# A change to a kernel

A Trainium2 kernel in Tile for eight cores. Each change is traced through the code before it is run; then its result is given, and at the end why.

## The inputs

From the reference program:

~~~python
kernel_name = 'mk_prb_d1_jaxref_r8_e028c8'
~~~

The reference program's inputs, by name, type and shape, before any split over the cores:

~~~text
L0_attn_x: bfloat16 [2, 1024, 128]
L0_attn_W: bfloat16 [128, 256]
L0_attn_b: bfloat16 [256]
L0_attn_gamma: bfloat16 [128]
L0_attn_beta: bfloat16 [128]
L0_ffn_g1: bfloat16 [128]
L0_ffn_g2: bfloat16 [128]
L0_ffn_w_down: bfloat16 [128, 64]
L0_ffn_wq: bfloat16 [64, 64]
L0_ffn_wk: bfloat16 [64, 64]
L0_ffn_wv: bfloat16 [64, 64]
L0_ffn_w_up: bfloat16 [64, 128]
L0_ffn_router_w: bfloat16 [128, 8]
L0_ffn_w1: bfloat16 [8, 128, 256]
L0_ffn_w2: bfloat16 [8, 256, 128]
L0_ffn_w3: bfloat16 [8, 128, 256]
~~~

## The kernel

This version passes the check below.

~~~python
import math
import numpy as np
import ml_dtypes
import concourse.bass as bass
from concourse import mybir
from concourse.replica_groups import get_dma_mask_from_physical
from concourse.libnrt import PhysicalAddress, logical_to_physical_core_id
DT = mybir.dt
ALU = mybir.AluOpType
ACTF = mybir.ActivationFunctionType
AX = mybir.AxisListType
F32, F32R, BF, FH = DT.float32, DT.float32r, DT.bfloat16, DT.float16
S, D, L, H, E, FF = 1024, 128, 64, 16, 8, 256
OFF = 68.0
NS = 32
BIG = 3.0e38
def input_shard_spec():
    return {"L0_attn_x": ("core_a", None, None)}
def _consts():
    bf = ml_dtypes.bfloat16
    p = np.arange(128)
    c0 = (1.0 + 1e-5) ** -0.5
    cen = (np.eye(128) - 1.0 / 128) * c0
    rowmask = (p[:, None] // 16 == np.arange(8)[None, :]).astype(np.float32)
    sel = np.zeros((128, 128), np.float32)
    for h in range(16):
        for e in range(2):
            for d in range(4):
                sel[4 * h + d, 8 * h + 4 * e + d] = 1
    pos = np.arange(S, dtype=np.float32)
    inv = (1.0 / np.float32(10000.0) ** (np.arange(0, 4, 2, dtype=np.float32) / np.float32(4))).astype(np.float32)
    ang = (pos[:, None] * inv[None, :]).astype(np.float32).astype(np.float64)
    co, si = np.cos(ang), np.sin(ang)
    tab = np.stack([co[:, 0], co[:, 0], co[:, 1], co[:, 1], -si[:, 0], si[:, 0], -si[:, 1], si[:, 1]], -1)
    tabk = tab.reshape(8, 128, 8).transpose(1, 0, 2).reshape(128, 64)
    par = (p[:, None] // 16 % 2 == np.arange(2)[None, :]).astype(np.float32)
    f32c = np.concatenate([cen, rowmask, tabk, np.eye(128), par], 1).astype(np.float32)
    hfc = np.eye(128).astype(np.float16).view(bf)
    bfc = np.concatenate([np.eye(128).astype(bf), sel.astype(bf), hfc], 1)
    jf, jb = [], []
    k = np.arange(128)
    i32 = np.arange(32)
    for j in range(4):
        own = tab.reshape(256, 4, 8)[:, j].reshape(2, 128, 8).transpose(1, 0, 2).reshape(128, 16) * 0.5
        m01 = np.where(k[:, None] <= 4 * i32[None, :] + j, BIG, 0.0)
        jf.append(np.concatenate([own, m01, m01 / BIG], 1))
        smask = np.where(np.arange(512)[None, :] <= 4 * p[:, None] + j, 0.0, -1e30)
        jb.append(smask)
    return f32c, bfc, np.stack(jf).astype(np.float32), np.stack(jb).astype(bf)
def kernel(tc, ins, outs):
    nc = tc.nc
    Pool, PE, DVE, ACT = mybir.EngineType.Pool, mybir.EngineType.PE, mybir.EngineType.DVE, mybir.EngineType.Activation
    V, A, G, T, Y = nc.vector, nc.scalar, nc.gpsimd, nc.tensor, nc.sync
    f32c_n, bfc_n, jf_n, jb_n = _consts()
    f32c_d = nc.inline_tensor(f32c_n, name="c_f32")
    bfc_d = nc.inline_tensor(bfc_n, name="c_bf")
    jf_d = nc.inline_tensor(jf_n, name="c_jf")
    jb_d = nc.inline_tensor(jb_n, name="c_jb")
    x = ins["L0_attn_x"]
    out = outs[0]
    g = lambda n: ins["L0_ffn_" + n]
    a_ = lambda n: ins["L0_attn_" + n]
    with tc.sbuf_pool(name="sb", bufs=1) as sb, tc.sbuf_pool(name="pp", bufs=5) as pp, \
            tc.psum_pool(name="ps", bufs=2) as ps:
        def st(shape, dt=F32, name=None):
            return sb.tile(shape, dt, name=name)
        def psS(dt=F32):
            return ps.tile([128, 1024 if dt == F32 else 2048], dt, name="psS" + str(dt), tag="S")
        def psM(dt=F32):
            return ps.tile([128, 512 if dt == F32 else 1024], dt, name="psM" + str(dt), tag="M")
        ev = st([128, 2, 2, 4, 128], BF, "ev")
        mine = [st([128, 128], BF, "mine%d" % u) for u in range(2)]
        xt = st([128, 8, 128], BF, "xt")
        xo = st([128, 2, 128], BF, "xo")
        cen = st([128, 128], F32, "cen")
        fc = st([128, 202], F32, "fc")
        bc = st([128, 384], BF, "bc")
        jf = st([128, 80], F32, "jf")
        jb = st([128, 512], BF, "jb")
        wd = st([128, 64], BF, "wd")
        g1 = st([128, 1], BF, "g1")
        g2 = st([128, 1], BF, "g2")
        wraw = st([64, 2, 64], BF, "wraw")
        wvr = st([64, 64], BF, "wvr")
        gw = st([128, 256], BF, "gw")
        bcol = st([128, 2], BF, "bcol")
        gam = st([128, 128], BF, "gam")
        bet = st([128, 128], BF, "bet")
        wup = st([64, 128], BF, "wup")
        rw = st([128, 8], BF, "rw")
        w1 = st([128, E, FF], BF, "w1")
        w3 = st([128, E, FF], BF, "w3")
        w2 = st([128, E, 2, 128], BF, "w2")
        xv = x[0].rearrange("(c p) d -> p c d", p=128)
        pid_g = G.partition_id()
        j_g = pid_g % 4
        G.dma_start(out=xo[:], in_=x[0].rearrange("(c p j) d -> p c j d", p=128, j=4)[:, :, bass.ds(j_g, 1), :].rearrange("p c o d -> p c (o d)"))
        G.dma_start(out=jf[:], in_=jf_d[bass.ds(j_g, 1)].rearrange("o p f -> p (o f)"))
        G.dma_start(out=jb[:], in_=jb_d[bass.ds(j_g, 1)].rearrange("o p f -> p (o f)"))
        warm = st([128, 512], BF, "warm")
        onesf = st([128, 1], F32, "onesf")
        dmy = st([128, 1], F32, "dmy")
        V.memset(onesf[:], 1.0)
        A.activation(dmy[:], onesf[:], ACTF.Exp)
        Y.dma_start(out=wd[:], in_=g("w_down")[:, :])
        Y.dma_start(out=cen[:], in_=f32c_d[:, 0:128])
        Y.dma_start(out=xt[:, 0:4, :], in_=xv[:, 0:4, :])
        Y.dma_start(out=wraw[:, 0, :], in_=g("wk")[:, :])
        Y.dma_start(out=wraw[:, 1, :], in_=g("wq")[:, :])
        Y.dma_start(out=wvr[:], in_=g("wv")[:, :])
        Y.dma_start(out=fc[:], in_=f32c_d[:, 128:330])
        A.dma_start(out=g1[:], in_=g("g1").rearrange("(p o) -> p o", o=1))
        A.dma_start(out=bc[:], in_=bfc_d[:, :])
        A.dma_start(out=xt[:, 4:8, :], in_=xv[:, 4:8, :])
        j_v = V.partition_id() % 4
        rmask = fc[:, 0:8]
        tabk = fc[:, 8:72].rearrange("p (c f) -> p c f", c=8)
        idf = fc[:, 72:200]
        pmask = fc[:, 200:202]
        hc = bc[:, 256:384].bitcast(FH)
        idb = bc[:, 0:128]
        sel = bc[0:64, 128:256]
        tabq = jf[:, 0:16].rearrange("p (c f) -> p c f", c=2)
        m01 = jf[:, 16:48]
        mk1 = jf[:, 48:80]
        vaug = st([128, 8, 16, 36], F32R, "vaug")
        kslot = st([128, 8, 16, 16], FH, "kslot")
        qslot = st([128, 2, 16, 16], FH, "qslot")
        mhalf = st([128, 10, 1], F32, "mhalf")
        def rsq(o_, i_, eps):
            n = i_.free_size()
            (G if eps == 128e-5 else V).tensor_scalar(out=o_, in0=i_, scalar1=eps, scalar2=None, op0=ALU.add)
            G.tensor_tensor(out=o_, in0=o_, in1=mhalf[:, 0:n, :] if len(o_.shape) == 3 else mhalf[:, 0:n, 0], op=ALU.pow)
        st6 = st([128, 10, 6], F32, "st6")
        mv = st([128, 10, 2], F32, "mv")
        r2 = st([128, 10, 1], F32, "r2")
        rr = st([128, 10, 1], F32, "rr")
        xT = st([128, 10, 128], BF, "xT")
        src = lambda c: xo[:, c, :] if c < 2 else xt[:, c - 2, :]
        def stats(c0, c1):
            for c in range(c0, c1):
                V.bn_stats(out=st6[:, c, :], in_=src(c))
                V.bn_aggr(out=mv[:, c, :], in_=st6[:, c, :])
        def x_transpose(c0, c1, eng):
            pt = psM(BF)
            for c in range(c0, c1):
                T.transpose(pt[:, (c - c0) * 128:(c - c0 + 1) * 128], src(c), idb)
            o_, i_ = xT[:, c0:c1, :], pt[:, 0:128 * (c1 - c0)].rearrange("p (c t) -> p c t", t=128)
            (A.copy(o_, i_) if eng is A else V.tensor_copy(o_, i_))
        def pw2(c0, c1):
            rsq(r2[:, c0:c1], mv[:, c0:c1, 1:2], 1e-10 / (1 + 1e-5))
        wdf = st([128, 64], F32, "wdf")
        g1f = st([128, 1], F32, "g1f")
        wdh = st([64, 128], FH, "wdh")
        wdl = st([64, 128], FH, "wdl")
        whi = st([128, 5, 64], FH, "whi")
        wlo = st([128, 5, 64], FH, "wlo")
        def rope_mul(psk, pss, tb, n, nm):
            kA = st([128, n, 16, 4], F32, nm + "A")
            kB = st([128, n, 16, 4], F32, nm + "B")
            bcst = lambda ap: ap.unsqueeze(2).to_broadcast([128, n, 16, 4])
            V.tensor_tensor(out=kA[:], in0=psk, in1=bcst(tb[:, :, 0:4]), op=ALU.mult)
            V.tensor_tensor(out=kB[:], in0=pss, in1=bcst(tb[:, :, 4:8]), op=ALU.mult)
            return kA, kB
        def rope_add(ab):
            V.tensor_tensor(out=ab[0][:], in0=ab[0][:], in1=ab[1][:], op=ALU.add)
            return ab[0]
        tk = st([128, 8, 8], F32, "tk")
        tq = st([128, 2, 8], F32, "tq")
        KT = st([128, 2, 1024], FH, "KT")
        def kv_mm(c0, c1, alloc):
            pk = alloc()
            n = c1 - c0
            pkv = pk[:, 0:256 * n].rearrange("p (c f) -> p c f", c=n)
            for c in range(c0, c1):
                o_ = pkv[:, c - c0, 0:192].rearrange("p (s f) -> p s f", s=3)
                T.matmul(o_, lhsT=xT[:, 2 + c, :], rhs=whi[:, 0::2, :], start=True, stop=False)
                T.matmul(o_, lhsT=xT[:, 2 + c, :], rhs=wlo[:, 0::2, :], start=False, stop=True)
            return pkv[:, :, 0:192].rearrange("p c (s h d) -> p c s h d", s=3, h=16)
        def k_mul(pkv, c0, c1):
            n = c1 - c0
            V.tensor_tensor(out=tk[:, c0:c1], in0=tabk[:, c0:c1], in1=r2[:, 2 + c0:2 + c1].to_broadcast([128, n, 8]), op=ALU.mult)
            ab = rope_mul(pkv[:, :, 0], pkv[:, :, 1], tk[:, c0:c1, :], n, "k%d" % c0)
            return rope_add(ab), c0, c1
        def k_hi(kk, eng=None):
            rk, c0, c1 = kk
            n = c1 - c0
            ks_ = kslot[:, c0:c1].rearrange("p c h s -> p (c h) s")
            rk_ = rk[:].rearrange("p c h d -> p (c h) d")
            o_, i_ = ks_[:, :, 0:8].rearrange("p x (t d) -> p x t d", t=2), rk_.unsqueeze(2).to_broadcast([128, n * 16, 2, 4])
            A.copy(o_, i_) if eng is A else V.tensor_copy(o_, i_)
            return ks_, rk_
        def k_lo(kk):
            ks_, rk_ = kk
            V.tensor_tensor(out=ks_[:, :, 8:12], in0=rk_, in1=ks_[:, :, 0:4], op=ALU.subtract)
        def k_trans(c0, c1):
            n = c1 - c0
            pt = psM(FH)
            for gg in range(2):
                for u in range(n):
                    T.transpose(pt[:, (gg * n + u) * 128:(gg * n + u + 1) * 128],
                                kslot[:, c0 + u, 8 * gg:8 * gg + 8, :].rearrange("p h s -> p (h s)"), hc)
            return pt[:, 0:256 * n].rearrange("p (a t) -> p a t", a=2)
        def k_evac(pt, c0, c1):
            V.tensor_copy(KT[:, :, c0 * 128:c1 * 128], pt)
        def v_mul(pkv, c0, c1):
            n = c1 - c0
            rv = st([128, n, 16, 4], F32, "rv%d" % c0)
            V.tensor_tensor(out=rv[:], in0=pkv[:, :, 2], in1=r2[:, 2 + c0:2 + c1, :].unsqueeze(3).to_broadcast([128, n, 16, 4]), op=ALU.mult)
            return rv, c0, c1
        def v_put(vv):
            rv, c0, c1 = vv
            va = vaug[:, c0:c1].rearrange("p c h e -> p (c h) e")
            rv_ = rv[:].rearrange("p c h d -> p (c h) d")
            G.tensor_copy(va[:, :, 0:4], rv_)
            G.tensor_tensor(out=va[:, :, 4:8], in0=rv_, in1=va[:, :, 0:4].bitcast(F32), op=ALU.subtract)
        def q_mm(u):
            pq = psM()
            o_ = pq[:, 0:128].rearrange("p (s f) -> p s f", s=2)
            T.matmul(o_, lhsT=xT[:, u, :], rhs=whi[:, 1:4:2, :], start=True, stop=False)
            T.matmul(o_, lhsT=xT[:, u, :], rhs=wlo[:, 1:4:2, :], start=False, stop=True)
            return pq[:, 0:128].rearrange("p (c s h d) -> p c s h d", c=1, s=2, h=16)
        def q_mul(pqv, u):
            V.tensor_tensor(out=tq[:, u:u + 1], in0=tabq[:, u:u + 1], in1=r2[:, u:u + 1].to_broadcast([128, 1, 8]), op=ALU.mult)
            return rope_add(rope_mul(pqv[:, :, 0], pqv[:, :, 1], tq[:, u:u + 1], 1, "q%d" % u)), u
        def q_hi(qq, eng=None):
            rq, u = qq
            qs_ = qslot[:, u]
            rq_ = rq[:, 0]
            o_, i_ = qs_.rearrange("p x (t d) -> p x t d", d=4)[:, :, 0:3:2, :], rq_.unsqueeze(2).to_broadcast([128, 16, 2, 4])
            A.copy(o_, i_) if eng is A else V.tensor_copy(o_, i_)
            return qs_, rq_
        def q_lo(qq):
            qs_, rq_ = qq
            V.tensor_tensor(out=qs_[:, :, 4:8], in0=rq_, in1=qs_[:, :, 0:4], op=ALU.subtract)
        qT = st([128, 2, 2, 128], FH, "qT")
        def q_trans(u):
            pt = psM(FH)
            for gg in range(2):
                T.transpose(pt[:, gg * 128:(gg + 1) * 128], qslot[:, u, 8 * gg:8 * gg + 8, :].rearrange("p h s -> p (h s)"), hc)
            return pt[:, 0:256]
        def q_evac(u, pts, eng=None):
            o_ = qT[:, u].rearrange("p a b -> p (a b)")
            A.copy(o_, pts) if eng is A else V.tensor_copy(o_, pts)
        qm = [[st([128, 2, 128], FH, "qm%d%d" % (u, i)) for i in range(2)] for u in range(2)]
        qxt = st([128, 128], FH, "qxt")
        def q_mask(u, pts):
            V.tensor_scalar(out=qm[u][0][:].rearrange("p a t -> p (a t)"), in0=pts[0], scalar1=pmask[:, 0:1], scalar2=None, op0=ALU.mult)
            A.activation(qm[u][1][:].rearrange("p a t -> p (a t)"), pts[1], ACTF.Copy, scale=pmask[:, 1:2])
        ksd = st([128, 2, 8, NS], FH, "ksd")
        mxs = st([128, 2, 16], F32, "mxs")
        def sample_mm(u):
            p1 = psM()
            for gg in range(2):
                o_ = p1[:, gg * 8 * NS:(gg + 1) * 8 * NS]
                T.matmul(o_, lhsT=qT[:, u, gg, :], rhs=ksd[:, gg].rearrange("p h k -> p (h k)"), start=True, stop=(u == 1))
                if u == 0:
                    T.matmul(o_.rearrange("p (h k) -> p h k", h=8), lhsT=idb,
                             rhs=jb[:, 0:NS].unsqueeze(1).to_broadcast([128, 8, NS]), start=False, stop=True)
            return p1
        def sample_max(u, p1):
            V.tensor_reduce(out=mxs[:, u, :], in_=p1[:, 0:16 * NS].rearrange("p (h k) -> p h k", h=16), axis=AX.X, op=ALU.max)
            V.tensor_scalar(out=qslot[:, u, :, 12:13], in0=mxs[:, u, :].unsqueeze(2), scalar1=-1.0, scalar2=-OFF, op0=ALU.mult, op1=ALU.add)
        xn = st([128, 8, 128], BF, "xn")
        xnT = st([128, 1024], BF, "xnT")
        xnf = st([128, 8, 128], F32, "xnf")
        xno = st([128, 2, 128], F32, "xno")
        bh = st([128, 3], F32, "bh")
        th = st([128, 1024], F32, "th")
        gv = st([128, 1024], F32, "gv")
        tkk = st([128, 1024], F32, "tkk")
        ga = st([128, 1024], F32, "ga")
        gb = st([128, 1024], F32, "gb")
        hs = st([128, 1024], F32, "hs")
        ho = st([128, 256], F32, "ho")
        base = st([128, 2, 128], F32, "base")
        yy = st([128, 2, 128], F32, "yy")
        mvy = st([128, 2, 2], F32, "mvy")
        sty = st([128, 2, 6], F32, "sty")
        ry = st([128, 2, 1], F32, "ry")
        wup8 = st([128, 128], F32, "wup8")
        g2s = st([128, 1], F32, "g2s")
        wr = st([128, 8], F32, "wr")
        def xn_(c0, c1):
            n = c1 - c0
            bc_ = lambda ap: ap.to_broadcast([128, n, 128])
            G.tensor_tensor(out=xnf[:, c0:c1, :], in0=xt[:, c0:c1, :], in1=bc_(mv[:, 2 + c0:2 + c1, 0:1]), op=ALU.subtract)
            G.tensor_tensor(out=xn[:, c0:c1, :], in0=xnf[:, c0:c1, :], in1=bc_(rr[:, 2 + c0:2 + c1, :]), op=ALU.mult)
        def xn_trans(k):
            pt = psM(BF)
            for c in range(4):
                T.transpose(pt[:, c * 128:(c + 1) * 128], xn[:, 4 * k + c, :], idb)
            return pt
        def xn_evac(k, pt):
            V.tensor_copy(xnT[:, k * 512:(k + 1) * 512], pt[:, 0:512])
        def proj(k, w):
            p_ = ps.tile([128, 512], F32, name="ph", tag="O") if w == 0 else psM()
            T.matmul(p_[:], lhsT=gw[:, w * 128:(w + 1) * 128], rhs=xnT[:, k * 512:(k + 1) * 512], start=True, stop=True)
            return p_
        def gate_h(k, ph):
            sl_ = slice(k * 512, (k + 1) * 512)
            A.activation(th[:, sl_], ph[:], ACTF.Tanh, scale=0.5, bias=bh[:, 0:1])
            G.tensor_scalar(out=th[:, sl_], in0=th[:, sl_], scalar1=0.5, scalar2=0.5, op0=ALU.mult, op1=ALU.add)
        def gate_k(k, pk_):
            sl_ = slice(k * 512, (k + 1) * 512)
            A.activation(tkk[:, sl_], pk_[:], ACTF.Tanh, scale=0.5, bias=bh[:, 1:2])
            G.tensor_scalar(out=ga[:, sl_], in0=tkk[:, sl_], scalar1=-0.5, scalar2=0.5, op0=ALU.mult, op1=ALU.add)
            if k == 1:
                G.tensor_scalar(out=tkk[:, sl_], in0=tkk[:, sl_], scalar1=-0.5, scalar2=-0.5, op0=ALU.mult, op1=ALU.add)
        def gval(k, ph):
            sl_ = slice(k * 512, (k + 1) * 512)
            V.scalar_tensor_tensor(out=gv[:, sl_], in0=ph[:], scalar=bh[:, 2:3], in1=th[:, sl_], op0=ALU.add, op1=ALU.max)
        def scan(i):
            sq = slice(i * 256, i * 256 + 256)
            if i < 2:
                V.scalar_tensor_tensor(out=gb[:, sq], in0=ga[:, sq], scalar=-1.0, in1=gv[:, sq], op0=ALU.add, op1=ALU.mult)
            else:
                G.tensor_tensor(out=gb[:, sq], in0=tkk[:, sq], in1=gv[:, sq], op=ALU.mult)
            V.tensor_tensor_scan(out=hs[:, sq], data0=ga[:, sq], data1=gb[:, sq],
                                 initial=0.0 if i == 0 else hs[:, sq.start - 1:sq.start], op0=ALU.mult, op1=ALU.add)
        def fill(pk1):
            kt1 = k_trans(1, 3)
            k_evac(kt1, 1, 3)
            xp = psM(BF)
            for c in range(6, 10):
                T.transpose(xp[:, (c - 6) * 128:(c - 5) * 128], src(c), idb)
            stats(5, 8)
            pw2(5, 7)
            yield
            V.tensor_copy(xT[:, 6:10, :], xp[:, 0:512].rearrange("p (c t) -> p c t", t=128))
            stats(8, 10)
            pw2(7, 10)
            rsq(rr[:], mv[:, :, 1:2], 1e-5)
            yield
            pk3 = kv_mm(3, 5, psM)
            yield
            k3 = k_mul(pk3, 3, 5)
            v3 = v_mul(pk3, 3, 5)
            k_lo(k_hi(k3))
            v_put(v3)
            pk5 = kv_mm(5, 7, psM)
            yield
            kt3 = k_trans(3, 5)
            k5 = k_mul(pk5, 5, 7)
            v5 = v_mul(pk5, 5, 7)
            v_put(v5)
            yield
            k_evac(kt3, 3, 5)
            k_lo(k_hi(k5))
            pk7 = kv_mm(7, 8, psM)
            xn_(0, 4)
            yield
            kt5 = k_trans(5, 7)
            k7 = k_mul(pk7, 7, 8)
            v7 = v_mul(pk7, 7, 8)
            v_put(v7)
            yield
            k_evac(kt5, 5, 7)
            k_lo(k_hi(k7))
            pq0 = q_mm(0)
            xn_(4, 8)
            yield
            kt7 = k_trans(7, 8)
            q0 = q_mul(pq0, 0)
            q_lo(q_hi(q0))
            yield
            k_evac(kt7, 7, 8)
            for c in range(2):
                V.tensor_scalar(out=xno[:, c, :], in0=xo[:, c, :], scalar1=mv[:, c, 0:1], scalar2=rr[:, c, :], op0=ALU.subtract, op1=ALU.mult)
            xp0 = xn_trans(0)
            yield
            qt0 = q_trans(0)
            xn_evac(0, xp0)
            yield
            q_evac(0, qt0)
            xp1 = xn_trans(1)
            ph = proj(0, 0)
            yield
            p1 = sample_mm(0)
            xn_evac(1, xp1)
            gate_h(0, ph)
            pk_ = proj(0, 1)
            yield
            sample_max(0, p1)
            gate_k(0, pk_)
            pw8 = psM()
            T.matmul(pw8[:, 0:128], lhsT=sel, rhs=wup[:], start=True, stop=True)
            yield
            V.tensor_copy(wup8[:], pw8[:, 0:128])
            qt0 = [q_trans(0), q_trans(0)]
            gval(0, ph)
            yield
            q_mask(0, qt0)
            ph = proj(1, 0)
            scan(0)
            yield
            gate_h(1, ph)
            pk_ = proj(1, 1)
            scan(1)
            yield
            gate_k(1, pk_)
            yield
            gval(1, ph)
            yield
            G.tensor_tensor(out=bx[:], in0=xo[:], in1=bet[:].unsqueeze(1).to_broadcast([128, 2, 128]), op=ALU.add)
            scan(2)
            yield
            scan(3)
            yield
            V.tensor_copy(ho[:].unsqueeze(2), hs[:].rearrange("p (i j) -> p i j", j=4)[:, :, bass.ds(j_v, 1)])
            pt = psM()
            for u in range(2):
                T.transpose(pt[:, u * 128:(u + 1) * 128], ho[:, u * 128:(u + 1) * 128], idf)
            yield
            V.tensor_tensor(out=yy[:], in0=xno[:], in1=pt[:, 0:256].rearrange("p (u d) -> p u d", u=2), op=ALU.subtract)
            for _ in range(12):
                yield
            for u in range(2):
                V.bn_stats(out=sty[:, u, :], in_=yy[:, u, :])
            for u in range(2):
                V.bn_aggr(out=mvy[:, u, :], in_=sty[:, u, :])
            rsq(ry[:], mvy[:, :, 1:2], 1e-6)
            for u in range(2):
                V.tensor_scalar(out=base[:, u, :], in0=yy[:, u, :], scalar1=mvy[:, u, 0:1], scalar2=ry[:, u, :], op0=ALU.subtract, op1=ALU.mult)
            G.tensor_tensor(out=base[:], in0=base[:], in1=gam[:].unsqueeze(1).to_broadcast([128, 2, 128]), op=ALU.mult)
            G.tensor_tensor(out=base[:], in0=base[:], in1=bx[:], op=ALU.add)
            yield
        def attention(us, fillers, started):
            todo = []
            for u in us:
                for b in range(4 * (u + 1)):
                    lo = max(0, 32 * b - 128 * u)
                    todo += [(u, b, lo, 128 - lo, c) for c in range(2)]
            N = len(todo)
            first = {u: min(t for t in range(N) if todo[t][0] == u) for u in us}
            last = {u: max(t for t in range(N) if todo[t][0] == u) for u in us}
            po, spt, Pt = {}, {}, {}
            def S_(t):
                u, b, lo, n, c = todo[t]
                spt[t] = s_ps = psS()
                for i in range(4):
                    for k in range(2):
                        gg, par = divmod(i, 2)
                        r0 = 32 * (2 * c + k)
                        T.matmul(s_ps[:, k * 512 + i * n:k * 512 + (i + 1) * n],
                                 lhsT=KT[r0:r0 + 32, gg, b * 128:(b + 1) * 128],
                                 rhs=qm[u][par][r0:r0 + 32, gg, lo:128], start=True, stop=True)
            def E_(t):
                u, b, lo, n, c = todo[t]
                Pt[t] = P = pp.tile([128, 2, 4, n], F32R, name="P", tag="P")
                A.activation(P[:].rearrange("p a h i -> p a (h i)"),
                             spt[t][:].rearrange("p (a c) -> p a c", a=2)[:, :, 0:4 * n], ACTF.Exp)
            def M_(t):
                u, b, lo, n, c = todo[t]
                if b >= 4 * u:
                    v = Pt[t][:, :, :, 0:32].rearrange("p a h i -> p (a h) i")
                    if True:
                        V.tensor_tensor(out=v, in0=v.bitcast(F32), in1=m01.unsqueeze(1).to_broadcast([128, 8, 32]), op=ALU.min)
                    else:
                        G.tensor_tensor(out=v, in0=v.bitcast(F32), in1=mk1.unsqueeze(1).to_broadcast([128, 8, 32]), op=ALU.mult)
            def PV_(t):
                u, b, lo, n, c = todo[t]
                if t == first[u]:
                    po[u] = ps.tile([36, 4, 128], F32, name="po%d" % u, tag="O")
                for k in range(2):
                    for i in range(4):
                        gg, par = divmod(i, 2)
                        h = 8 * gg + 2 * (2 * c + k) + par
                        gq, p_ = divmod(h, 4)
                        w0 = 36 * h - 9 * p_
                        T.matmul(po[u][:, gq, lo:128], lhsT=vaug[:, b].rearrange("p h e -> p (h e)")[:, w0:w0 + 36],
                                 rhs=Pt[t][:, k, i, :], start=(t == first[u] and k == 0 and i == 0), stop=(t == last[u] and k == 1 and i == 3), skip_group_check=True)
                if t == last[u]:
                    started(u, po[u])
            for t in range(N + 2):
                if t == 18:
                    yield
                if t < N:
                    S_(t)
                    E_(t)
                if 1 <= t <= N:
                    M_(t - 1)
                for f in fillers[1:]:
                    next(f, None)
                if t >= 2:
                    PV_(t - 2)
                if t == N and fillers:
                    hp = ps.tile([128, 512], F32, name="hp", tag="O")
                    for q in range(2):
                        T.matmul(hp[:], lhsT=warm[:, 0:128], rhs=warm[:], start=True, stop=True)
                for f in list(fillers):
                    next(f, None)
        xa = st([128, 2, 128], F32, "xa")
        xaT = st([128, 2, 128], F32, "xaT")
        ts = st([128, 2, 128], BF, "ts")
        tT = st([128, 2, 128], BF, "tT")
        ss = st([128, 2, 1], F32, "ss")
        r3 = st([128, 2, 1], F32, "r3")
        jnk = st([128, 2, 128], F32, "jnk")
        gate = st([128, 2, 8], F32, "gate")
        acc = st([128, 2, 2, 128], F32, "acc")
        lg = st([128, 2, 8], F32, "lg")
        m8 = st([128, 2, 8], F32, "m8")
        nb_ = st([128, 2, 1], F32, "nb")
        gs = st([128, 2, 2], F32, "gs")
        oT = st([36, 2, 4, 128], F32, "oT")
        rl = st([128, 2, 16, 1], F32, "rl")
        on = st([128, 2, 16, 8], F32, "on")
        onT = st([128, 2, 128], F32, "onT")
        gsx = st([128, 2, 128], BF, "gsx")
        gts = st([128, 2, 128], BF, "gts")
        bx = st([128, 2, 128], F32, "bx")
        okj = st([128, 16], F32, "okj")
        ones16 = st([128, 16], F32, "ones16")
        cnt = st([128, 2], F32, "cnt")
        oki = st([1, 2], DT.int32, "oki")
        def chain(u, po, check):
            A.copy(oT[:, u], po[:])
            yield
            pt = psM()
            for gq in range(4):
                T.transpose(pt[:, gq * 36:(gq + 1) * 36], oT[:, u, gq, :], idf[0:36, 0:36])
            yield
            ptv = pt[:, 0:144].rearrange("p (h e) -> p h e", h=16)
            V.reciprocal(rl[:, u], ptv[:, :, 8:9])
            V.tensor_tensor(out=on[:, u], in0=ptv[:, :, 0:8], in1=rl[:, u].to_broadcast([128, 16, 8]), op=ALU.mult)
            yield
            pt2 = psM()
            T.transpose(pt2[:, 0:128], on[:, u].rearrange("p h e -> p (h e)"), idf)
            yield
            V.tensor_copy(onT[:, u], pt2[:, 0:128])
            yield
            pu = psM()
            if u == 0:
                T.matmul(pu[:], lhsT=warm[:, 0:128], rhs=warm[:], start=True, stop=True)
            T.matmul(pu[:, 0:128], lhsT=onT[:, u], rhs=wup8[:], start=True, stop=True)
            yield
            V.tensor_tensor(out=xa[:, u, :], in0=xno[:, u, :], in1=pu[:, 0:128], op=ALU.add)
            V.scalar_tensor_tensor(out=jnk[:, u, :], in0=xa[:, u, :], scalar=1.0, in1=xa[:, u, :], op0=ALU.mult, op1=ALU.mult, accum_out=ss[:, u, :])
            rsq(r3[:, u, :], ss[:, u, :], 128e-5)
            yield
            pt = psM()
            T.transpose(pt[:, 0:128], xa[:, u, :], idf)
            yield
            A.copy(xaT[:, u, :], pt[:, 0:128])
            V.tensor_scalar(out=ts[:, u, :], in0=xa[:, u, :], scalar1=r3[:, u, :], scalar2=None, op0=ALU.mult)
            yield
            ptt = psM(BF)
            T.transpose(ptt[:, 0:128], ts[:, u, :], idb)
            pl = psM()
            T.matmul(pl[:, 0:8], lhsT=xaT[:, u, :], rhs=wr[:], start=True, stop=True)
            yield
            V.tensor_scalar(out=tT[:, u, :], in0=ptt[:, 0:128], scalar1=g2s[:], scalar2=None, op0=ALU.mult)
            V.tensor_copy(lg[:, u, :], pl[:, 0:8])
            V.max(out=m8[:, u, :], in_=lg[:, u, :])
            V.tensor_scalar(out=nb_[:, u, :], in0=m8[:, u, 0:1], scalar1=m8[:, u, 1:2], scalar2=r3[:, u, :], op0=ALU.subtract, op1=ALU.mult)
            yield
            A.activation(nb_[:, u, :], nb_[:, u, :], ACTF.Tanh, scale=0.5)
            yield
            V.tensor_scalar(out=gs[:, u, 0:1], in0=nb_[:, u, :], scalar1=0.5, scalar2=0.5, op0=ALU.mult, op1=ALU.add)
            V.tensor_scalar(out=gs[:, u, 1:2], in0=nb_[:, u, :], scalar1=-0.5, scalar2=0.5, op0=ALU.mult, op1=ALU.add)
            V.tensor_scalar(out=gate[:, u, :], in0=lg[:, u, :], scalar1=m8[:, u, 0:1], scalar2=gs[:, u, 0:1], op0=ALU.is_equal, op1=ALU.mult)
            V.tensor_scalar(out=lg[:, u, :], in0=lg[:, u, :], scalar1=m8[:, u, 1:2], scalar2=gs[:, u, 1:2], op0=ALU.is_equal, op1=ALU.mult)
            V.tensor_tensor(out=gate[:, u, :], in0=gate[:, u, :], in1=lg[:, u, :], op=ALU.max)
            if check:
                V.scalar_tensor_tensor(out=okj[:], in0=rl[:, u].rearrange("p h o -> p (h o)"), scalar=1e-32, in1=ones16[:], op0=ALU.is_gt, op1=ALU.mult, accum_out=cnt[:, u:u + 1])
            yield
        class Moe:
            def __init__(self, u):
                self.u, self.hid, self.ph, self.sl, self.py = u, {}, {}, {}, {}
            def H(self, i, banks=None, warmups=0):
                self.H1(i, banks, warmups)
                self.H3(i)
            def H1(self, i, banks=None, warmups=0):
                if banks:
                    hv = [t_[:].rearrange("p (e c) -> p e c", e=2) for t_ in banks]
                else:
                    t_ = psS()
                    for q in range(warmups):
                        T.matmul(t_[:, 512 * (q % 2):512 * (q % 2) + 512], lhsT=warm[:, 0:128], rhs=warm[:], start=True, stop=True)
                    hv = [t_[:].rearrange("p (e w c) -> p e w c", e=2, w=2)[:, :, k] for k in range(2)]
                self.half(i, hv[0], w1, tT[:, self.u, :])
                self.ph[i] = hv
            def H3(self, i):
                hv = self.ph[i]
                self.half(i, hv[1], w3, None if self.u == 0 and i == 3 else tT[:, self.u, :])
                self.ph[i] = hv[1]
                self.sl[i] = sl = pp.tile([128, 2, 256], BF, name="sl", tag="sl")
                A.activation(sl[:], hv[0], ACTF.Silu)
            def half(self, i, h, w, rhs):
                for q in range(2):
                    for f in range(2):
                        T.matmul(h[:, q, f * 128:(f + 1) * 128], lhsT=w[:, 2 * i + q, f * 128:(f + 1) * 128], rhs=gts[:, q, :] if rhs is None else rhs, start=True, stop=True)
            def D(self, i):
                self.hid[i] = hd = pp.tile([128, 2, 2, 128], BF, name="hid", tag="hid")
                V.tensor_tensor(out=hd[:].rearrange("p e f t -> p e (f t)"), in0=self.sl[i][:], in1=self.ph[i], op=ALU.mult)
            def Y(self, i):
                if self.u == 0 and i == 3:
                    self.pz = pz = ps.tile([128, 512], F32, name="pz", tag="O")
                    for q in range(2):
                        for f in range(2):
                            T.matmul(pz[:, 0:128], lhsT=self.hid[i][:, q, f], rhs=w2[:, 6 + q, f, :], start=(q + f == 0), stop=(q + f == 2))
                    return
                self.py[i] = py = (ps.tile([128, 512], F32, name="py", tag="O"), psM())
                for q in range(2):
                    for f in range(2):
                        T.matmul(py[q][:, 0:128], lhsT=self.hid[i][:, q, f], rhs=w2[:, 2 * i + q, f, :], start=(f == 0), stop=(f == 1))
            def prev(self, i, q):
                return (xa, base)[q][:, self.u, :] if i == 0 else acc[:, self.u, q, :]
            def stt(self, i, q, out, prev):
                e = 2 * i + q
                V.scalar_tensor_tensor(out=out, in0=self.py[i][q][:, 0:128], scalar=gate[:, self.u, e:e + 1],
                                       in1=prev, op0=ALU.mult, op1=ALU.add)
            def EA(self, i):
                self.stt(i, 0, acc[:, self.u, 0, :], self.prev(i, 0))
            def OA(self, i):
                u, e = self.u, 2 * i + 1
                gy = pp.tile([128, 128], F32, name="gy", tag="gy")
                A.activation(gy[:], self.py[i][1][:, 0:128], ACTF.Copy, scale=gate[:, u, e:e + 1])
                G.tensor_tensor(out=acc[:, u, 1, :], in0=gy[:], in1=self.prev(i, 1), op=ALU.add)
            def pre(self):
                V.tensor_tensor(out=acc[:, self.u, 0, :], in0=acc[:, self.u, 0, :], in1=acc[:, self.u, 1, :], op=ALU.add)
            def mix(self):
                G.tensor_tensor(out=mine[self.u][:], in0=acc[:, self.u, 0, :], in1=acc[:, self.u, 1, :], op=ALU.add)
            def last(self):
                V.tensor_tensor(out=mine[0][:], in0=acc[:, 0, 0, :], in1=self.pz[:, 0:128], op=ALU.add)
            def G1(self):
                for q in range(2):
                    G.tensor_scalar(out=gsx[:, q, :], in0=ts[:, 0, :], scalar1=gate[:, 0, 6 + q:7 + q], scalar2=None, op0=ALU.mult)
            def G2(self):
                pg = psM(BF)
                for q in range(2):
                    T.transpose(pg[:, q * 128:(q + 1) * 128], gsx[:, q, :], idb)
                A.activation(gts[:].rearrange("p e t -> p (e t)"), pg[:, 0:256], ACTF.Copy, scale=g2s[:])
            def all(self):
                if self.u == 0:
                    self.G1()
                    self.G2()
                for i in range(4):
                    self.H(i)
                    self.D(i)
                    self.Y(i)
                    if i < 3 or self.u == 1:
                        self.EA(i)
                        self.OA(i)
                if self.u == 0:
                    self.pre()
                    self.last()
                else:
                    self.mix()
        with tc.manual_schedule(engines={PE, DVE, ACT, Pool}):
            V.memset(warm[:], 0.0)
            G.memset(ones16[:], 1.0)
            V.memset(vaug[:, 0:4, :, 9:36].bitcast(F32), 0.0)
            G.memset(mhalf[:], -0.5)
            G.memset(kslot[:, :, :, 12:16], 1.0)
            G.memset(qslot[:, :, :, 12:16], 0.0)
            pwm = ps.tile([128, 512], F32, name="pwm", tag="O")
            def heat(n):
                for k in range(n):
                    T.matmul(pwm[:], lhsT=warm[:, 0:128], rhs=warm[:], start=True, stop=True)
            heat(7)
            V.tensor_copy(g1f[:], g1[:])
            V.tensor_scalar(out=wdf[:], in0=wd[:], scalar1=g1f[:], scalar2=None, op0=ALU.mult)
            pw = psM()
            T.matmul(pw[0:64, 0:128], lhsT=wdf[:], rhs=cen[:], start=True, stop=True)
            A.copy(wdh[:], pw[0:64, 0:128])
            stats(2, 3)
            pw2(2, 3)
            x_transpose(2, 6, A)
            V.tensor_tensor(out=wdl[:], in0=pw[0:64, 0:128], in1=wdh[:], op=ALU.subtract)
            stats(0, 2)
            pw2(0, 2)
            stats(3, 5)
            pw = psM()
            pwv = pw[:, 0:320].rearrange("p (a f) -> p a f", a=5)
            swo = pwv[:, 2:4, :].rearrange("p m (a two) -> p m a two", two=2)
            swi = wraw[:].rearrange("p m (a two) -> p m a two", two=2)
            for i, w_ in enumerate((wdh, wdl)):
                T.matmul(pwv[:, 0:2, :], lhsT=w_[:], rhs=wraw[:], start=(i == 0), stop=False, skip_group_check=True)
                T.matmul(swo[:, :, :, 0], lhsT=w_[:], rhs=swi[:, :, :, 1], start=False, stop=False, skip_group_check=True)
                T.matmul(swo[:, :, :, 1], lhsT=w_[:], rhs=swi[:, :, :, 0], start=False, stop=False, skip_group_check=True)
                T.matmul(pwv[:, 4, :], lhsT=w_[:], rhs=wvr[:], start=False, stop=(i == 1), skip_group_check=True)
            A.copy(whi[:], pwv)
            x_transpose(0, 2, A)
            V.tensor_tensor(out=wlo[:], in0=pwv, in1=whi[:], op=ALU.subtract)
            pw2(3, 5)
            heat(2)
            pk0 = kv_mm(0, 1, psS)
            pq1 = q_mm(1)
            k0 = k_hi(k_mul(pk0, 0, 1), A)
            q1 = q_hi(q_mul(pq1, 1), A)
            pk1 = kv_mm(1, 3, psS)
            k_lo(k0)
            q_lo(q1)
            heat(3)
            kt0 = k_trans(0, 1)
            qt1 = q_trans(1)
            for gg in range(2):
                V.tensor_tensor(out=ksd[:, gg], in0=kt0[:, gg, 0:NS].unsqueeze(1).to_broadcast([128, 8, NS]),
                                in1=rmask.unsqueeze(2).to_broadcast([128, 8, NS]), op=ALU.mult)
            q_evac(1, qt1, A)
            A.copy(KT[:, :, 0:128], kt0)
            heat(1)
            p1 = sample_mm(1)
            heat(3)
            k1 = k_hi(k_mul(pk1, 1, 3), A)
            sample_max(1, p1)
            qt1 = [q_trans(1), q_trans(1)]
            heat(1)
            k_lo(k1)
            q_mask(1, qt1)
            v0 = v_mul(pk0, 0, 1)
            v1 = v_mul(pk1, 1, 3)
            V.tensor_copy(vaug[:, :, :, 8:9].rearrange("p c h o -> p (c h) o"), onesf[:].unsqueeze(2).to_broadcast([128, 128, 1]))
            v_put(v0)
            v_put(v1)
            G.memset(vaug[:, 4:8, :, 9:36].bitcast(F32), 0.0)
            Y.dma_start(out=gw[:], in_=a_("W")[:, :])
            Y.dma_start(out=bcol[:], in_=a_("b").rearrange("(a p) -> p a", a=2))
            Y.dma_start(out=wup[:], in_=g("w_up")[:, :])
            Y.dma_start(out=rw[:], in_=g("router_w")[:, :])
            Y.dma_start(out=g2[:], in_=g("g2").rearrange("(p o) -> p o", o=1))
            Y.dma_start(out=gam[:], in_=a_("gamma")[:].partition_broadcast(128))
            Y.dma_start(out=bet[:], in_=a_("beta")[:].partition_broadcast(128))
            Y.dma_start(out=w1[:], in_=g("w1").rearrange("e d f -> d e f"))
            Y.dma_start(out=w3[:], in_=g("w3").rearrange("e d f -> d e f"))
            Y.dma_start(out=w2[:], in_=g("w2").rearrange("e (a p) d -> p e a d", p=128))
            G.memset(ev[:].rearrange("p b c j d -> p (b c j d)").bitcast(F32), 0.0)
            V.tensor_scalar(out=bh[:, 0:2], in0=bcol[:], scalar1=0.5, scalar2=None, op0=ALU.mult)
            V.tensor_scalar(out=bh[:, 2:3], in0=bcol[:, 0:1], scalar1=0.5, scalar2=None, op0=ALU.add)
            V.tensor_scalar(out=g2s[:], in0=g2[:], scalar1=math.sqrt(128.0), scalar2=None, op0=ALU.mult)
            V.tensor_scalar(out=wr[:], in0=rw[:], scalar1=g2s[:], scalar2=None, op0=ALU.mult)
            fl = fill(pk1)
            chs, active = {}, [fl]
            def started(u, po):
                chs[u] = chain(u, po, True)
                if u == 1:
                    active.append(chs[u])
            att = attention((1, 0), active, started)
            next(att)
        if True:
            for _ in att:
                pass
            ch0, ch1 = chs[0], chs[1]
            with tc.manual_schedule(engines={PE, DVE, ACT, Pool}):
                a, b = Moe(1), Moe(0)
                c = lambda: next(ch0, None)
                c()
                A.activation(dmy[0:36], oT[:, 0, 0, 0:1], ACTF.Silu)
                a.H(0, (ps.tile([128, 512], F32, name="h1", tag="O"), psM()))
                hp = psS()
                for q in range(2):
                    T.matmul(hp[:, 0:512], lhsT=warm[:, 0:128], rhs=warm[:], start=True, stop=True)
                for _ in ch1:
                    pass
                for _ in fl:
                    pass
                c()
                a.H(1)
                c()
                c()
                a.H1(2)
                c()
                a.D(0)
                c()
                a.H3(2)
                c()
                a.D(1)
                c()
                a.Y(0)
                c()
                a.OA(0)
                a.D(2)
                c()
                a.EA(0)
                c()
                c()
                a.H(3)
                a.Y(1)
                a.OA(1)
                b.H(0, warmups=1)
                a.Y(2)
                c()
                b.G1()
                a.D(3)
                a.OA(2)
                b.H(1)
                b.D(0)
                a.EA(1)
                a.Y(3)
                a.OA(3)
                b.H(2)
                a.EA(2)
                b.D(1)
                b.G2()
                b.Y(0)
                b.OA(0)
                b.H(3)
                b.D(2)
                a.EA(3)
                b.Y(1)
                b.OA(1)
                a.mix()
                b.EA(0)
                pf = psM()
                T.matmul(pf[0:1, 0:2], lhsT=onesf[:], rhs=cnt[:], start=True, stop=True)
                b.Y(2)
                b.OA(2)
                b.EA(1)
                b.D(3)
                V.tensor_copy(oki[:, 0:1], pf[0:1, 0:1])
                V.tensor_tensor(out=oki[:, 1:2], in0=oki[:, 0:1], in1=pf[0:1, 1:2], op=ALU.add)
                b.Y(3)
                b.EA(2)
                b.pre()
                b.last()
            def refine():
                for u in range(2):
                    for h in range(16):
                        gg, hh = divmod(h, 8)
                        V.tensor_scalar(out=qxt[:], in0=qm[u][h % 2][:, gg, :], scalar1=rmask[:, hh:hh + 1], scalar2=None, op0=ALU.mult)
                        p1 = psS()
                        for kc in range(u + 1):
                            o_ = p1[:, kc * 512:(kc + 1) * 512]
                            T.matmul(o_, lhsT=qxt[:], rhs=KT[:, gg, kc * 512:(kc + 1) * 512], start=True, stop=kc < u)
                            if kc == u:
                                T.matmul(o_, lhsT=idb, rhs=jb[:], start=False, stop=True)
                        V.tensor_reduce(out=mxs[:, u, h:h + 1], in_=p1[:, 0:512 * (u + 1)], axis=AX.X, op=ALU.max)
                    V.tensor_tensor(out=mxs[:, u, :], in0=qslot[:, u, :, 12], in1=mxs[:, u, :], op=ALU.subtract)
                    V.tensor_copy(qslot[:, u, :, 12:13], mxs[:, u, :].unsqueeze(2))
                    q_mask(u, [q_trans(u), q_trans(u)])
            okv = nc.values_load(oki[0:1, 1:2], engines=[PE, DVE, ACT, Pool, mybir.EngineType.SP])
            with tc.If(okv != 4096, preferred_fallthrough_block=False):
                refine()
                for _ in attention((1, 0), [], lambda u, po: [0 for _ in chain(u, po, False)]):
                    pass
                for u in (1, 0):
                    Moe(u).all()
            with tc.collective(replica_groups=[list(range(8))], shared_outs=[ev[:]], sems=1) as cc:
                def gather():
                    recv = cc.sems[0]
                    for arm in tc.SwitchCoreId([Pool], n=128):
                        r = arm.logical % 8
                        base_l = arm.logical - r
                        pa = lambda l: logical_to_physical_core_id(l, 0)
                        if r == 0:
                            rinc = sum(bin(get_dma_mask_from_physical(pa(base_l + q), pa(base_l))).count("1") for q in range(1, 8))
                            cc.wait_entry_barrier(synchronizes=[])
                            cc.wait_inc(recv, rinc, acquire=[ev[:]])
                        else:
                            tgt = pa(base_l)
                            mask = get_dma_mask_from_physical(arm.pa.phys, tgt)
                            ta = PhysicalAddress.from_phys(tgt)
                            cc.remote_dma_fused([bass.RemoteDMATransfer(dma_engine_mask=mask, pieces=[
                                ([bass.Src(mine[u][:])], [bass.Dst(ev[:, r // 4, u, r % 4, :], rid=ta.rid, pnc=ta.pnc, write_sem=recv.sem)])
                                for u in (1, 0)])])
                gather()
            ov = out.rearrange("b (c p j) d -> b p c j d", c=2, j=4)
            for u in (1, 0):
                (A, Y)[u].dma_start(out=ov[0, :, u, 0], in_=mine[u][:])
            Y.dma_start(out=ov[1].rearrange("p c j d -> p c (j d)"), in_=ev[:, 1].rearrange("p c j d -> p c (j d)"))
            A.dma_start(out=ov[0, :, :, 1:4].rearrange("p c j d -> p c (j d)"), in_=ev[:, 0, :, 1:4].rearrange("p c j d -> p c (j d)"))
~~~

## The check

Each version is built for the chip and then run in the instruction-level simulator with its race detector on. The run must end, and the outputs must be finite and agree with the reference within bounds. A version can fail by a data race, a semaphore race, a deadlock, NaN or inf, wrong values, a read of memory that it has not written, or a refusal by the build. The simulator fills memory that was never written with NaN and refuses most reads of bytes that still belong to an earlier tile. Tile gives a tile its slot at its first write; tiles of one tag take their slots in the order in which the code first writes them, while other ready work may be reordered; a deadlock over slots is found when the kernel is built.

## Change 1, to the kernel above

~~~diff
--- before.py
+++ after.py
@@ -128,9 +128,7 @@
         qslot = st([128, 2, 16, 16], FH, "qslot")
         mhalf = st([128, 10, 1], F32, "mhalf")
         def rsq(o_, i_, eps):
-            n = i_.free_size()
-            (G if eps == 128e-5 else V).tensor_scalar(out=o_, in0=i_, scalar1=eps, scalar2=None, op0=ALU.add)
-            G.tensor_tensor(out=o_, in0=o_, in1=mhalf[:, 0:n, :] if len(o_.shape) == 3 else mhalf[:, 0:n, 0], op=ALU.pow)
+            G.tensor_scalar(out=o_, in0=i_, scalar1=eps, scalar2=-0.5, op0=ALU.add, op1=ALU.pow)
         st6 = st([128, 10, 6], F32, "st6")
         mv = st([128, 10, 2], F32, "mv")
         r2 = st([128, 10, 1], F32, "r2")
@@ -788,9 +786,9 @@
                 b.H(1)
                 b.D(0)
                 a.EA(1)
+                b.H(2)
                 a.Y(3)
                 a.OA(3)
-                b.H(2)
                 a.EA(2)
                 b.D(1)
                 b.G2()
@@ -799,9 +797,9 @@
                 b.H(3)
                 b.D(2)
                 a.EA(3)
+                a.mix()
                 b.Y(1)
                 b.OA(1)
-                a.mix()
                 b.EA(0)
                 pf = psM()
                 T.matmul(pf[0:1, 0:2], lhsT=onesf[:], rhs=cnt[:], start=True, stop=True)
~~~

### Trace

1. Hunk 1 (`rsq`): the V-or-G add followed by a G `tensor_tensor` pow against `mhalf` becomes one `G.tensor_scalar(out=o_, in0=i_, scalar1=eps, scalar2=-0.5, op0=ALU.add, op1=ALU.pow)`. It touches `r2`, `rr`, `r3`, `ry` (written) and `mv`, `ss`, `mvy` (read).
   Hunk 2: `b.H(2)` moves ahead of `a.Y(3)` and `a.OA(3)`. It touches tag S, tag "sl", and the PE and ACT queues.
   Hunk 3: `a.mix()` moves ahead of `b.Y(1)` and `b.OA(1)`. It touches the Pool queue, `acc[:, 1]` and `mine[1]`.

2. Hunk 1, arithmetic. Old value: (i + eps)^(-0.5), since `mhalf` holds -0.5. New value: op0 add eps, then op1 pow -0.5, with tensor in0 as the base, so it is the same. Arguments are variances or a sum of squares plus a positive eps (smallest about 1e-10), so a non-negative base gives no NaN.

3. Hunk 1, operands. `rsq(r2[:, c0:c1], mv[:, c0:c1, 1:2], ...)` has out [128, n, 1] and in [128, n, 1]; for r3, `r3[:, u, :]` and `ss[:, u, :]` are both [128, 1]. All are SBUF fp32, so the Trainium skill's ban on GpSimd touching PSUM is not met. Is pow legal on Pool with an immediate? Pow already runs there as `G.tensor_tensor(..., op=ALU.pow)`, and two-op immediates already run there in `gate_h`. The combination itself is new. The Trainium skill does not say which ALU ops the Pool form of this instruction accepts, so a small build risk remains.

4. Hunk 1, ordering. Previously DVE wrote r2 and Pool read it; now Pool reads `mv` straight after DVE `bn_aggr`. Is that crossing ordered? Both are tiles accessed inside TileContext, where manual scheduling fixes order per engine and the tracked RAW dependency supplies the semaphore. Readers of r2, such as `k_mul` on V, already waited on Pool's final write. The Pool instruction uses one element per partition per chunk, in the same partitions, so no Q7 core reads another's share. `mhalf` is still memset but no longer read, which is harmless.

5. Hunk 1, Pool blocking. The first `pw2(2, 3)` follows `stats(2, 3)`; the Pool items ahead of it are memsets. The late `ry` call follows both `bn_aggr`, and V's `base` reads it afterwards. For r3 the add was already on Pool. No DVE instruction ahead of an `mv` write needs a later Pool result.

6. Hunk 2, tag S (2 slots). First writes in order: hp, a.H(1), a.H1(2), a.H(3), b.H(0), b.H(1), b.H(2), b.H(3). b.H(2) reuses b.H(0)'s slot, freed by `b.D(0)` and b's first Silu. `b.D(0)` stands on DVE after `a.D(3)` and before `a.EA(1)`; it needs only b.H(0) and its Silu, both earlier on PE and ACT. Does anything ahead of `b.D(0)` need `a.Y(3)`, now behind b.H(2)? `a.EA(0)` needs a.Y(0), the chain steps need earlier PE work, and `a.D(3)` needs a.H(3). None does.

7. Hunk 2, ACT and the other tags. The Silu of b.H(2) now precedes `a.OA(3)`. Before it comes `a.OA(2)`, needing a.Y(2), already issued. "sl" has 5 slots; b's third is the seventh, reusing a's second, read by the early `a.D(1)`. `a.Y(3)` takes O after a.Y(1)'s (freed by `a.EA(1)`) and M after a.Y(1)'s (freed by `a.OA(1)`); b.H(2) uses neither tag, so those sequences are unchanged. "gy" and "hid" orders also hold.

8. Hunk 2, data. `b.H(2)` reads `tT[:, 0]`, written by chain 0 before b.H(0); only i == 3 uses `gts`, and b.H(3) stays after `b.G2()`.

9. Hunk 3. `mix` reads `acc[:, 1, 0]` (last written by `a.EA(3)`, one line above) and `acc[:, 1, 1]` (last written by Pool in `a.OA(3)`). All four terms are in before the sum. Pool now waits for DVE `a.EA(3)` before b.OA(1)'s add. EA(3) follows `b.D(2)`, needing PE b.H(2) and its Silu, neither behind b.OA(1). ACT's gy for b.OA(1) is the sixth of 5 slots, freed by Pool's a.OA(0) add; b.OA(2)'s needs a.OA(1)'s. Both are ahead of mix. b.Y(1)'s O slot needs `a.EA(3)`, which needs nothing from mix. No cycle closes.

10. Weighing: the moves keep every slot order and producer before its reader. The riskiest new access is Pool's fused add/pow reading `mv`, ordered by the tracked dependency on `bn_aggr`; its residual risk is operand acceptance at build. The forecast is a pass.

Verdict before the run: it passes the check (chance of passing: 82 in 100).

### Result

The version was refused by the build.

~~~text
AssertionError: tensor_scalar on nc.gpsimd: op0=add and op1=pow must each be one of bypass, add, subtract, mult, max, min, is_equal, is_gt, is_ge, is_le, is_lt, the Pool engine's TENSOR_SCALAR op set (neuron-cc: NCC_IXCG966 "Instruction engine check failed (Pool)"; a bit-vector op pair is a Vector-engine-only form there, NCC_IBIR766). not_equal and the bit-vector ops run on nc.vector.tensor_scalar; divide, pow, mod and abs_max on neither engine's tensor_scalar
~~~

## Trying a fix

Step 3 of the trace already named this risk: it asks whether pow with an immediate is legal on Pool and leaves operand acceptance open. The message answers it: for `G.tensor_scalar` in `rsq`, op0=add is in the Pool set and op1=pow is not, and pow is on neither engine's tensor_scalar. So the pow has to return to the `G.tensor_tensor` against `mhalf`; the add may stay on Pool.

~~~diff
--- before.py
+++ after.py
@@ -129,5 +129,7 @@
         mhalf = st([128, 10, 1], F32, "mhalf")
         def rsq(o_, i_, eps):
-            G.tensor_scalar(out=o_, in0=i_, scalar1=eps, scalar2=-0.5, op0=ALU.add, op1=ALU.pow)
+            n = i_.free_size()
+            G.tensor_scalar(out=o_, in0=i_, scalar1=eps, scalar2=None, op0=ALU.add)
+            G.tensor_tensor(out=o_, in0=o_, in1=mhalf[:, 0:n, :] if len(o_.shape) == 3 else mhalf[:, 0:n, 0], op=ALU.pow)
         st6 = st([128, 10, 6], F32, "st6")
         mv = st([128, 10, 2], F32, "mv")
~~~

The add alone is in the accepted set and already ran on Pool for `r3`; the pow is the instruction of the passing kernel. Both keep the whole `rsq` on Pool, as the change intended, and add no tile. The add now waits on Pool for `bn_aggr`, with the same start partitions in both instructions. The remaining risk is in the moves of `b.H(2)` and `a.mix()`, which the build refusal hid; their slot orders recount without a cycle. Chance of passing: 88 in 100.

The patched version passed the check.

The run confirms that this build accepts add and pow as two Pool instructions, and that the moves of `b.H(2)` and `a.mix()` pass together with them; neither move was run alone, and the patched version was not run on a chip. The patch cures the fault. It gives up the one-instruction form, while every add of `rsq` stays on Pool. "The add now waits on Pool for `bn_aggr`" fails for `r3`, whose add reads `ss`.

## Why change 1 failed

The build holds each op of a Pool `tensor_scalar` to a short set, a rule that the message itself gives; neither scheduling nor data plays any part. Before the change, `rsq` kept within it: its `tensor_scalar` held only the add, and pow ran as `G.tensor_tensor` with the exponent read from `mhalf`. Moving the fused form to `nc.vector` would be refused too.

On a chip. The build refuses this version, so no program exists and nothing reaches a chip.

The trace in hindsight. Step 3 went wrong. It asked the right question and then leaned on two neighbours: `G.tensor_tensor(..., op=ALU.pow)` shows pow in another instruction form, and the two-op immediates in `gate_h` show only `mult` and `add` in this one. The step itself called the combination new, yet left it as "a small build risk". Step 5 has a slip that did not decide the result: besides memsets, the three `G.dma_start` calls for `xo`, `jf` and `jb` also stand ahead of the first `pw2(2, 3)` on Pool.

The printed code held a hint. The replaced `rsq` kept a tile `mhalf` filled with -0.5 and spent a second instruction to supply that exponent as a tensor, while the add beside it was already a `tensor_scalar`, on Pool for `eps == 128e-5`. Every other Pool `tensor_scalar` printed uses only `mult` or `add`. That does not prove the restriction, but it deserved far more weight.

Step 10 named operand acceptance at build as the residual risk, which was the place of the failure, and still forecast a pass. The refusal said nothing of the moves in hunks 2 and 3; the patched version keeps both and passed.

To carry over. When a change folds an op from one instruction form into another on the same engine, check that the new form accepts that op: here pow was accepted in Pool's `tensor_tensor` and refused in its `tensor_scalar`. An exponent kept in a constant tile for an extra instruction is a hint that the immediate form may be unavailable.
